# A change to a kernel

A Trainium2 kernel in raw Bass. Each change is traced through the code before it is run; then its result is given, and at the end why.

## The inputs

From the reference program:

~~~python
kernel_name = 'mk_seq_preln_d2_jaxref_r8_c53f82'
~~~

The reference program's inputs, by name, type and shape:

~~~text
L0_attn_x: float32 [2, 1024, 256]
L0_attn_Wq: float32 [256, 256]
L0_attn_Wk: float32 [256, 256]
L0_attn_Wv: float32 [256, 256]
L0_attn_Wo: float32 [256, 256]
L0_ffn_weight: float32 [256, 256]
L0_ffn_gamma: float32 [256]
L0_ffn_beta: float32 [256]
L0_ffn_ln_weight: float32 [256]
L0_ffn_ln_bias: float32 [256]
L1_attn_W_Q: float32 [16, 256, 128]
L1_attn_W_K: float32 [16, 256, 128]
L1_attn_W_V: float32 [16, 256, 128]
L1_attn_W_O: float32 [16, 128, 256]
L1_attn_b_Q: float32 [16, 128]
L1_attn_b_K: float32 [16, 128]
L1_attn_b_V: float32 [16, 128]
L1_attn_b_O: float32 [256]
L1_ffn_gate_weight: float32 [64, 256]
L1_ffn_Wg: float32 [64, 176, 256]
L1_ffn_Wu: float32 [64, 176, 256]
L1_ffn_Wd: float32 [64, 256, 176]
L1_ffn_Sg: float32 [352, 256]
L1_ffn_Su: float32 [352, 256]
L1_ffn_Sd: float32 [256, 352]
~~~

## The kernel

This version passes the check below. Parts that the changes do not touch are left out, as marked.

~~~python
from contextlib import ExitStack
import numpy as np
import concourse.bass as bass
from concourse import mybir
F32 = mybir.dt.float32
F16 = mybir.dt.float16
BF16 = mybir.dt.bfloat16
U32 = mybir.dt.uint32
ALU = mybir.AluOpType
ACT = mybir.ActivationFunctionType
AX = mybir.AxisListType
ds = bass.ds
P = 128
B, S, D = 2, 1024, 256
T = B * S
NT = T // P
BT = S // P
DC = D // P
# ... lines 19 to 23 left out
E, M, C = 64, 176, 96
MH = M // 2
K, NG, TG = 6, 8, 3
# ... lines 27 to 31 left out
OOB = 65536
ZD = 24
def constants():
# ... lines 35 to 42 left out
    before = (np.arange(P)[:, None] < np.arange(P)[None, :]).astype(np.float32)
    iota = np.broadcast_to(np.arange(C, dtype=np.float32), (P, C))
    token = np.arange(T, dtype=np.float32).reshape(NT, P).T
    last = np.where(np.arange(P) == C - 1, OOB, -T).astype(np.float32)[:, None]
# ... lines 47 to 51 left out
def build(nc, t_in, out):
    g = Prog()
    with ExitStack() as ctx:
        def sb(name, shape, dt=F32, c=ctx):
            return c.enter_context(nc.sbuf_tensor(name, shape, dt))
        made = {}
        def sem(name):
            if name not in made:
                made[name] = ctx.enter_context(nc.semaphore(name))
            return made[name]
        g.sb, g.sem, g.t = sb, sem, t_in
        g.bank = [ctx.enter_context(nc.psum_tensor(f"bank{i}", [P, 2, 512], F32)) for i in range(4)]
        g.x = sb("x", [P, NT, D])
        g.identf = sb("identf", [P, P])
# ... lines 66 to 73 left out
        g.lrows = nc.dram_tensor("last_rows", (E, D), F32, kind="Internal").ap()
# ... lines 75 to 98 left out
def load(nc, g):
    s_x, s_c, s_v = g.sem("ld_x"), g.sem("ld_const"), g.sem("ld_cast")
    with ExitStack() as c:
        maskf = g.sb("maskf", [P, P], F32, c)
        with nc.Block() as block:
            @block.sync
            def _(sp):
                sp.dma_start(g.identf[:, :], g.t["c_ident"]).then_inc(s_c, 16)
                sp.dma_start(maskf[:, :], g.t["c_mask"]).then_inc(s_c, 16)
                sp.dma_start(g.x[:, :, :], g.t["x"].rearrange("b (n p) d -> p (b n) d", p=P)).then_inc(s_x, 16)
            @block.gpsimd
            def _(pool):
                pool.memset(g.zero[:, :], 0.0)
            @block.vector
            def _(dve):
                dve.wait_ge(s_c, 32)
                dve.tensor_copy(g.identh[:, :], g.identf[:, :]).then_inc(s_v, 1)
                dve.tensor_copy(g.identb[:, :], g.identf[:, :]).then_inc(s_v, 1)
                dve.tensor_copy(g.maskb[:, :], maskf[:, :]).then_inc(s_v, 1)
                dve.wait_ge(s_x, 16)
                dve.wait_ge(s_v, 3)
def norm(nc, g, tag, kind, loads=None, pool_work=None):
    s_sq, s_ch = [g.sem(f"{tag}_{n}") for n in ("sqrt", "chain")]
    s_st, s_ag, s_xn, s_tr = [g.sem(f"n_{n}") for n in ("stats", "aggr", "xn", "tr")]
# ... lines 123 to 126 left out
    with ExitStack() as c:
# ... lines 128 to 135 left out
        with nc.Block() as block:
            def evac(eng, p):
                eng.wait_ge(s_tr, N0 // 2 + p + 1)
                for c_ in range(DC):
# ... lines 140 to 147 left out
                    elif kind == "ffn":
                        ins = eng.activation(dst, src, ACT.Identity, bias=g.lnb[:, c_:c_ + 1],
                                             scale=g.lnw[:, c_:c_ + 1])
# ... lines 151 to 154 left out
            def _(dve):
# ... lines 156 to 161 left out
                if tag == "n0":
                    for t in range(NT):
                        dve.bn_stats(st[:, t, :], g.x[:, t, :]).then_inc(s_st, 1)
                for t in range(NT):
                    if tag == "n0":
                        dve.wait_ge(s_st, N0 + t + 1)
# ... lines 168 to 188 left out
                for t in range(NT):
                    dve.tensor_scalar(xn[:, t, :], g.x[:, t, :], g.mean[:, t:t + 1], g.rstd[:, t:t + 1],
                                      ALU.subtract, ALU.mult).then_inc(s_xn, 1)
# ... lines 192 to 203 left out
            def _(act):
                for lv in range(levels):
                    act.wait_ge(s_ch, 3 if lv == 0 else 11)
                    act.activation(sq[:, :], ve, ACT.Sqrt).then_inc(s_sq, 1)
                if kind == "split":
                    for p in range(NT // 2):
                        act.wait_ge(s_tr, N0 // 2 + p + 1)
                        for c_ in range(DC):
                            act.activation(g.xs[0][:, c_, p * 256:(p + 1) * 256],
                                           g.bank[p % 2][:, 0, c_ * 256:(c_ + 1) * 256], ACT.Copy).then_inc(s_hi, 1)
                else:
                    for p in range(0, NT // 2, 2):
                        evac(act, p)
            @block.tensor
            def _(pe):
                for p in range(NT // 2):
                    pe.wait_ge(s_xn, N0 + 2 * p + 2)
                    if p >= 2:
                        pe.wait_ge(s_ev[p % 2], N0 // 4 + p // 2)
                    for c_ in range(DC):
                        for j in range(2):
                            ins = pe.transpose(g.bank[p % 2][:, 0, (2 * c_ + j) * P:(2 * c_ + j + 1) * P],
                                               xn[:, 2 * p + j, c_ * P:(c_ + 1) * P], g.identf[:, :])
                    ins.then_inc(s_tr, 1)
            @block.gpsimd
            def _(pool):
                if pool_work:
                    pool_work(pool)
            @block.sync
            def _(sp):
                if loads:
                    loads(sp)
                if kind == "keep":
                    xv = g.xrows.rearrange("(n p) d -> p n d", p=P)
                    for q in range(4):
                        sp.wait_ge(s_xn, N0 + 4 * q + 4)
                        sp.dma_start(xv[:, 4 * q:4 * q + 4, :], xn[:, 4 * q:4 * q + 4, :]).then_inc(s_kept, 16)
                    sp.wait_ge(s_kept, 64)
# ... lines 242 to 246 left out
def ffn_weights(g, c):
    s_in, s_scale, s_ab, s_all, s_sg = [g.sem(f"fw_{n}") for n in ("in", "scale", "absmax", "all", "sign")]
# ... lines 249 to 265 left out
    def scaled(dve):
        dve.wait_ge(s_all, 1)
        dve.tensor_scalar(gam[:, :], gam[:, :], am[:, 1:2], None, ALU.mult).then_inc(s_scale, 1)
# ... lines 269 to 287 left out
def l0_qkv(nc, g, sign, absmax, all_reduce, scaled):
    w, rope = g.w0, g.rope
    s_mm, s_sw = g.sem("q0_mm"), g.sem("q0_scaled")
    s_rot, s_v, s_add, s_hi, s_lo = [g.sem(f"q0_{n}") for n in ("rot", "v", "add", "hi", "lo")]
    with ExitStack() as c:
        rot = [g.sb(f"rot{i}", [P, 2, 2 * D], F32, c) for i in range(2)]
        with nc.Block() as block:
            @block.tensor
            def _(pe):
                pe.wait_ge(s_sw, 1)
                for t in range(NT):
                    if t >= 2:
                        pe.wait_ge(s_rot, t - 1)
                        pe.wait_ge(s_v, t - 1)
                    for half in range(2):
                        cols = slice(0, 512) if half == 0 else slice(512, 768)
                        for c_ in range(DC):
                            ins = pe.matmul(g.bank[2 * half + t % 2][:, 0, 0:cols.stop - cols.start],
                                            g.xT[:, c_, t * P:(t + 1) * P], w[:, c_, cols],
                                            start=(c_ == 0), stop=(c_ == DC - 1))
                    ins.then_inc(s_mm, 1)
            @block.vector
            def _(dve):
                absmax(dve)
                dve.tensor_scalar(w[:, :, D:2 * D], w[:, :, D:2 * D], float(DH0) ** -0.5, None,
                                  ALU.mult).then_inc(s_sw, 1)
# ... lines 314 to 322 left out
                for t in range(NT):
                    dve.wait_ge(s_mm, t + 1)
                    ps = g.bank[t % 2][:, 0, :]
# ... lines 326 to 343 left out
            def _(pool):
                all_reduce(pool)
                for t in range(NT):
                    pool.wait_ge(s_rot, t + 1)
                    r = rot[t % 2]
                    pool.tensor_tensor(r[:, 0, :], r[:, 0, :], r[:, 1, :], ALU.add).then_inc(s_add, 1)
            @block.scalar
            def _(act):
                sign(act)
                for t in range(NT):
                    act.wait_ge(s_mm, t + 1)
                    hs = slice(t // BT * H, (t // BT + 1) * H)
                    act.activation(g.v0[:, hs, t % BT, :], g.bank[2 + t % 2][:, 0, 0:D].rearrange(
                        "p (h d) -> p h d", d=DH0), ACT.Copy).then_inc(s_v, 1)
                    act.wait_ge(s_add, t + 1)
                    r = rot[t % 2][:, 0, :].rearrange("p (q h d) -> p q h d", q=2, h=H)
                    for q in range(2):
                        ins = act.activation(g.qk[:, hs, t % BT, q, 0:DH0], r[:, q], ACT.Copy)
                    ins.then_inc(s_hi, 1)
def l0_attention(nc, g, w_begin, w_split, w_load, w_store):
# ... lines 364 to 383 left out
    with ExitStack() as c:
# ... lines 385 to 407 left out
        with nc.Block() as block:
# ... lines 409 to 481 left out
            def max_scores(pe, t, m, s):
# ... lines 483 to 487 left out
                ps = s1_place(t)
                keys = kT[s].rearrange("p t d -> p (t d)")
                for c4 in range(-(-(i + 1) // 4)):
                    w_ = min(4, i + 1 - 4 * c4) * P
                    diag = c4 == i // 4
# ... lines 493 to 563 left out
            def _(act):
                def zt_copy(q):
                    act.wait_ge(pv_ready, q + 2)
                    act.activation(zts[:, :], zT, ACT.Copy).then_inc(zt_out, 1)
                def pair(which, p, n0, s0):
                    for h in range(2):
                        n, s = n0 + h, s0 + h
                        for k in range(BT):
                            act.wait_ge(st_ready, n * BT + (k + 1))
                            if which != "first" and h == 0 and k == 0:
                                act.wait_ge(pv_ready, p)
                            kb = ORDER[k]
                            act.activation(pT[s][:, off[kb]:off[kb + 1]], ST[k % 2][:, 0:(BT - kb) * P],
                                           ACT.Exp).then_inc(e_ready, 1)
                            if which != "first" and h * BT + k == ZT_STEP:
                                zt_copy(p - 1)
                all_pairs(act, pair)
                zt_copy(NP - 1)
# ... lines 582 to 618 left out
def l1_weights(g, c):
# ... lines 620 to 622 left out
    parts = [g.sb(f"pw_part{i}", [P, 2, DC * 3 * P], F16, c) for i in range(2)]
    scale = g.sb("pw_scale", [P, 1], F32, c)
# ... lines 625 to 630 left out
    def begin(pool):
        pool.memset(scale[:, :], float(DH1) ** -0.5).then_inc(s_set, 1)
        pool.wait_ge(s_set, 1)
    def split(pool, q):
        n, at = width(q), done(q)
        pool.wait_ge(s_in[q % 2], 16 * (q // 2 + 1))
        if q < H:
            wq = w[q % 2].rearrange("p (c n) -> p c n", c=DC)[:, :, 0:P]
            pool.tensor_tensor(wq, wq, scale[:, :].unsqueeze(2).to_broadcast([P, DC, P]), ALU.mult).then_inc(s_split, 1)
# ... lines 640 to 643 left out
        pool.tensor_copy(parts[q % 2][:, 0, 0:n], w[q % 2][:, 0:n]).then_inc(s_split, 1)
        pool.wait_ge(s_split, at + 1)
        pool.tensor_tensor(parts[q % 2][:, 1, 0:n], w[q % 2][:, 0:n], parts[q % 2][:, 0, 0:n],
                           ALU.subtract).then_inc(s_split, 1)
    def load(sp, q):
        if q >= 2:
            sp.wait_ge(s_split, done(q - 1))
        src = g.t["wqkv1"][q].rearrange("p c n -> p (c n)") if q < H else \
            g.t["wo1"][:, 2 * (q - H):2 * (q - H) + 2, :].rearrange("p h n -> p (h n)")
        sp.dma_start(w[q % 2][:, 0:width(q)], src).then_inc(s_in[q % 2], 16)
    def store(sp, q):
        sp.wait_ge(s_split, done(q + 1))
        out = g.w1h[q] if q < H else g.wo1h[:, :, (q - H) * 2 * D:(q - H + 1) * 2 * D].rearrange("a p n -> p a n")
        sp.dma_start(out, parts[q % 2][:, :, 0:width(q)]).then_inc(g.s_parts[q % 2], 16)
    return begin, split, load, store
LAG = 5
PSCALE = 32768.0
NCH = 6
def l1_fetch(g, eng, n, par, first):
    sem = g.sem("a1_w_first") if first else g.sem(f"a1_w{par}")
# ... lines 664 to 666 left out
def l1_attention(nc, g, b):
    PREP = {0: 0, 1: 1, 3: 2, 4: 3, 6: 4, 7: 5}
    NBUF = 4
# ... lines 670 to 678 left out
    def all_heads(eng, head):
# ... lines 680 to 683 left out
        head(eng, N0 + H - 1, 1, "last")
    def steps(which):
        return range(BT + (LAG + 1 if which == "last" else 0))
# ... lines 687 to 690 left out
    with ExitStack() as c:
        probs = [g.sb(f"a1{b}_p{i}", [P, max(blocks[i::NBUF]) * P], F32, c) for i in range(NBUF)]
        parts = [g.sb(f"a1{b}_ph{i}", [P, 2 * max(blocks[i::NBUF]) * P], F16, c) for i in range(NBUF)]
# ... lines 694 to 727 left out
        def prep_hi(act, k, par, n):
# ... lines 729 to 734 left out
            else:
                act.activation(prep_dst(k, par, 0), G_ps[k % 2], ACT.Copy).then_inc(g_hi, 1)
        def prep_lo(dve, k, par, n):
            dve.wait_ge(g_hi, n * NCH + (k + 1))
            if k < 4:
                ins = dve.scalar_tensor_tensor(prep_dst(k, par, 1), G_ps[k % 2], g.bias[par][:, k // 2:k // 2 + 1],
                                               prep_dst(k, par, 0), ALU.add, ALU.subtract)
# ... lines 742 to 744 left out
        def prep_due(which, j):
            if j > BT - 1 and which == "last":
# ... lines 747 to 749 left out
            return None if which == "last" or j - 1 not in PREP else (PREP[j - 1], False)
# ... lines 751 to 756 left out
        with nc.Block() as block:
            @block.sync
            def _(sp):
                for n in range(N0, N0 + H):
                    for j in range(BT):
                        w_ = 2 * blocks[j] * P
                        sp.wait_ge(p_lo, n * BT + (j + 1))
                        if n * BT + j >= NBUF:
                            sp.wait_ge(v_done, n * BT + (j + 1 - NBUF))
                        sp.dma_start_transpose(turned[j % NBUF][:, 0:2 * blocks[j], :],
                                               parts[j % NBUF][:, 0:w_]).then_inc(pt_in[j % NBUF], 16)
            @block.gpsimd
            def _(pool):
                def next_weights(n, par):
# ... lines 771 to 774 left out
                    pool.tensor_tensor(g.bias[par][:, :], g.bqk[:, ds(hb, 1), :].rearrange("p o q -> p (o q)"),
                                       g.bscale[:, :], ALU.mult).then_inc(b_ready, 1)
                    l1_fetch(g, pool, hb, par, False)
                def head(eng, n, par, which, more):
                    for j in range(BT):
# ... lines 780 to 782 left out
                        eng.tensor_tensor(rinv[:, par, j:j + 1], rinv[:, par, j:j + 1], g.pscale[:, :],
                                          ALU.mult).then_inc(r_ready, 1)
# ... lines 785 to 789 left out
                for par in range(2):
                    head(pool, N0 + H - 2 + par, par, "last", b + 1 < B)
            @block.tensor
            def _(pe):
# ... lines 794 to 801 left out
                def scores(eng, n, par, at_start, j):
# ... lines 803 to 808 left out
                    ps = S_ps[j % 4]
                    for c4 in range(-(-nb // 4)):
                        w_ = min(4, nb - 4 * c4) * P
                        diag = c4 == i // 4
                        for a, k_ in PARTS:
                            ins = eng.matmul(ps[:, c4 * 512:c4 * 512 + w_], qT[par][a][:, i * P:(i + 1) * P],
                                             kT[par][k_][:, c4 * 512:c4 * 512 + w_],
                                             start=(a, k_) == PARTS[0],
                                             stop=(a, k_) == PARTS[-1] and not diag)
                        if diag:
                            ins = eng.matmul(ps[:, i * P:(i + 1) * P], g.identb[:, :], g.maskb[:, :],
# ... lines 820 to 837 left out
                def head(eng, n, par, which):
                    for j in steps(which):
                        if j + 1 < BT:
                            scores(eng, n, par, which == "first" and b == 0, j + 1)
                        elif j + 1 == BT and which != "last":
                            scores(eng, n + 1, 1 - par, False, 0)
                        if j in PREP and which != "last":
# ... lines 845 to 857 left out
            def _(act):
                for k in range(NCH):
                    prep_hi(act, k, 0, N0)
                def head(eng, n, par, which):
                    for j in steps(which):
                        if (e := earlier(which, j, LAG + 1)) is not None and e[0] in (3, 7):
# ... lines 864 to 866 left out
                            eng.activation(z_dst(nn, jj // 4, 0), z_src, ACT.Copy,
                                           scale=1.0 / PSCALE).then_inc(z_hi, 1)
# ... lines 869 to 879 left out
                        if (e := earlier(which, j, 1)) is not None:
# ... lines 881 to 886 left out
                            eng.activation(parts[slot][:, 0:w_], probs[slot][:, 0:w_], ACT.Copy,
                                           scale=rinv[:, p_, jj:jj + 1]).then_inc(p_hi, 1)
                all_heads(act, head)
            @block.vector
            def _(dve):
# ... lines 892 to 898 left out
                def head(eng, n, par, which):
                    for j in steps(which):
# ... lines 901 to 905 left out
                        if (e := earlier(which, j, LAG + 1)) is not None and e[0] in (3, 7):
# ... lines 907 to 910 left out
                            eng.scalar_tensor_tensor(z_dst(nn, half, 1), z_src, 1.0 / PSCALE,
                                                     z_dst(nn, half, 0), ALU.mult,
# ... lines 913 to 915 left out
                        elif j + 1 == BT and which != "last":
# ... lines 917 to 920 left out
                        if (e := earlier(which, j, 2)) is not None:
# ... lines 922 to 925 left out
                            eng.scalar_tensor_tensor(parts[slot][:, w_:2 * w_], probs[slot][:, 0:w_],
                                                     rinv[:, p_, jj:jj + 1], parts[slot][:, 0:w_],
                                                     ALU.mult, ALU.subtract).then_inc(p_lo, 1)
                all_heads(dve, head)
def proj_out1(nc, g, b):
    PARTS = [(0, 0), (0, 1), (1, 0)]
    s_mm, s_add, s_bo, s_bv, s_c = [g.sem(f"o1_{n}") for n in ("mm", "add", "bo", "bv_part", "const")]
    N0 = b * BT
    with nc.Block() as block:
        @block.tensor
        def _(pe):
            if b == 0:
                pe.wait_ge(s_bv, 2)
                for h in range(H):
                    for a, w_ in PARTS:
                        ins = pe.matmul(g.bank[0][:, 0, 0:D], g.bvp[:, a, h:h + 1].to_broadcast([P, P]),
                                        g.wo1p[w_][:, h, :], start=(h == 0 and (a, w_) == PARTS[0]),
                                        stop=(h == H - 1 and (a, w_) == PARTS[-1]))
                ins.then_inc(s_bv, 1)
            for n in range(BT):
                if n >= 2:
                    pe.wait_ge(s_add, N0 + n - 1)
                for h in range(H):
                    for a, w_ in PARTS:
                        ins = pe.matmul(g.bank[2 + n % 2][:, 0, 0:D], g.z[a][:, h, n * P:(n + 1) * P],
                                        g.wo1p[w_][:, h, :], start=(h == 0 and (a, w_) == PARTS[0]),
                                        stop=(h == H - 1 and (a, w_) == PARTS[-1]))
                ins.then_inc(s_mm, 1)
        @block.vector
        def _(dve):
            if b == 0:
                dve.tensor_copy(g.bvp[:, 0, :], g.bv[:, :]).then_inc(s_bv, 1)
                dve.wait_ge(s_bv, 1)
                dve.tensor_tensor(g.bvp[:, 1, :], g.bv[:, :], g.bvp[:, 0, :], ALU.subtract).then_inc(s_bv, 1)
                dve.wait_ge(s_bv, 3)
                dve.tensor_tensor(g.bo[:, :], g.bank[0][:, 0, 0:D], g.bo[:, :], ALU.add).then_inc(s_c, 1)
            for n in range(BT):
                t = b * BT + n
                dve.wait_ge(s_mm, N0 + n + 1)
                dve.wait_ge(s_bo, N0 + n + 1)
                dve.tensor_tensor(g.x[:, t, :], g.bank[2 + n % 2][:, 0, 0:D], g.x[:, t, :],
                                  ALU.add).then_inc(s_add, 1)
                if n:
                    dve.wait_ge(s_add, N0 + n)
                    dve.bn_stats(g.stats[:, t - 1, :], g.x[:, t - 1, :])
            dve.wait_ge(s_add, N0 + BT)
            dve.bn_stats(g.stats[:, b * BT + BT - 1, :], g.x[:, b * BT + BT - 1, :])
        @block.gpsimd
        def _(pool):
            pool.wait_ge(s_c, 1)
            for n in range(BT):
                pool.tensor_tensor(g.x[:, b * BT + n, :], g.x[:, b * BT + n, :], g.bo[:, :],
                                   ALU.add).then_inc(s_bo, 1)
def proj_out0(nc, g):
    s_t, s_c, s_mm, s_add, s_z = [g.sem(f"o0_{n}") for n in ("turn", "copy", "mm", "add", "z")]
    with ExitStack() as c:
        g.z = g.sb("z0", [P, NT, D], F32, c)
        zT = [g.sb(f"o0_zT{i}", [P, DC, P], F32, c) for i in range(2)]
        with nc.Block() as block:
            @block.tensor
            def _(pe):
                def out(n):
# ... lines 988 to 993 left out
                    ins.then_inc(s_mm, 1)
                for n in range(NT):
# ... lines 996 to 998 left out
                    for k in range(DC):
                        ins = pe.transpose(g.bank[n % 2][:, 0, k * P:(k + 1) * P],
                                           g.z[:, n, k * P:(k + 1) * P], g.identf[:, :])
# ... lines 1002 to 1006 left out
            def _(dve):
                def add(n):
                    dve.wait_ge(s_mm, n + 1)
                    dve.tensor_tensor(g.x[:, n, :], g.bank[2 + n % 2][:, 0, 0:D], g.x[:, n, :],
                                      ALU.add).then_inc(s_add, 1)
# ... lines 1012 to 1014 left out
                for n in range(NT):
                    dve.wait_ge(s_t, n + 1)
                    if n >= 2:
                        dve.wait_ge(s_mm, n - 1)
                    dve.tensor_copy(zT[n % 2][:, :, :], g.bank[n % 2][:, 0, 0:DC * P].rearrange(
                        "p (k q) -> p k q", k=DC)).then_inc(s_c, 1)
                    if n:
                        add(n - 1)
                    if n >= 2:
                        row_stats(n - 2)
                add(NT - 1)
# ... lines 1026 to 1028 left out
            def _(act):
                for t in range(NT):
                    b0 = t // BT
                    src = g.zl[:, b0 * H:(b0 + 1) * H, (t % BT) * DH0:(t % BT + 1) * DH0]
                    act.activation(g.z[:, t, :].rearrange("p (h d) -> p h d", d=DH0), src,
                                   ACT.Copy).then_inc(s_z, 1)
def l0_ffn(nc, g):
    s_mm, s_bt, s_add = [g.sem(f"f0_{n}") for n in ("mm", "beta", "add")]
    with nc.Block() as block:
        @block.tensor
        def _(pe):
            for t in range(NT):
                if t >= 4:
                    pe.wait_ge(s_add, t - 3)
                for c_ in range(DC):
                    ins = pe.matmul(g.bank[t % 4][:, 0, 0:D], g.xT[:, c_, t * P:(t + 1) * P], g.wf[:, c_, :],
                                    start=(c_ == 0), stop=(c_ == DC - 1))
                ins.then_inc(s_mm, 1)
        @block.gpsimd
        def _(pool):
            for t in range(NT):
                pool.tensor_tensor(g.x[:, t, :], g.x[:, t, :], g.beta[:, :], ALU.add).then_inc(s_bt, 1)
        @block.vector
        def _(dve):
            for t in range(NT):
                dve.wait_ge(s_mm, t + 1)
                dve.wait_ge(s_bt, t + 1)
                dve.tensor_tensor(g.x[:, t, :], g.bank[t % 4][:, 0, 0:D], g.x[:, t, :], ALU.add).then_inc(s_add, 1)
                if t:
                    dve.wait_ge(s_add, t)
                    dve.bn_stats(g.stats[:, t - 1, :], g.x[:, t - 1, :])
            dve.wait_ge(s_add, NT)
            dve.bn_stats(g.stats[:, NT - 1, :], g.x[:, NT - 1, :])
def l1_buffers(nc, g, c2):
    g.wsplit = [g.sb(f"wsplit{i}", [P, 2, DC, 3 * P], F16, c2) for i in range(2)]
    g.xs = [g.sb(f"x_part{a}", [P, DC, T], F16, c2) for a in range(2)]
    g.vs = [[g.sb(f"v_part{i}{a}", [P, BT, P], F16, c2) for a in range(2)] for i in range(2)]
    g.z = [g.sb(f"z1_part{a}", [P, H, S], F16, c2) for a in range(2)]
    g.wo1p = [g.sb(f"wo1_part{a}", [P, H, D], F16, c2) for a in range(2)]
    g.bqk = g.sb("bqk1", [P, H, 2], F32, c2)
    g.bv = g.sb("bv1", [P, H], F32, c2)
    g.bias = [g.sb(f"bias{i}", [P, 2], F32, c2) for i in range(2)]
    g.bscale = g.sb("bscale", [P, 2], F32, c2)
    g.pscale = g.sb("p_scale", [P, 1], F32, c2)
    g.bo = g.sb("bo1", [P, D], F32, c2)
    g.bvp = g.sb("bv_part", [P, 2, H], F16, c2)
# ... lines 1075 to 1084 left out
    def scales(pool):
        pool.memset(g.bscale[:, 0:1], float(DH1) ** -0.5).then_inc(s_set, 1)
        pool.memset(g.bscale[:, 1:2], 1.0).then_inc(s_set, 1)
        pool.memset(g.pscale[:, :], PSCALE).then_inc(s_set, 1)
        pool.wait_ge(s_set, 3)
        pool.wait_ge(s_in, 48)
        for n in range(2):
            pool.tensor_tensor(g.bias[n][:, :], g.bqk[:, n, :], g.bscale[:, :], ALU.mult).then_inc(b_ready, 1)
    return loads, scales
XB = 16
XG = 4
XP = 10
def moe(nc, g, out):
    with ExitStack() as c:
        g.xT = g.sb("xT1", [P, DC, T], F32, c)
        g.wk = g.sb("wk", [P, NT, 8], F32, c)
        g.src = g.sb("src", [C, E], U32, c)
        g.dst = g.sb("dst", [C, E], U32, c)
        g.wovT = g.sb("wovT", [E, T], F32, c)
        with ExitStack() as c1:
            g.xn = g.sb("xn", [P, NT, D], F32, c)
            norm(nc, g, "n3", "keep")
        with ExitStack() as c2:
            g.wgu = [g.sb(f"wgu{i}", [P, DC, 2 * M], F32, c2) for i in range(XP)]
# ... lines 1109 to 1117 stand in the diff
    sd = g.sb("sd", [P, NMS, D], F32, c)
    before = g.sb("before", [P, P], F32, c)
    beforeb = g.sb("beforeb", [P, P], BF16, c)
    onesb = g.sb("onesb", [P, P], BF16, c)
    iota = g.sb("iota", [P, C], F32, c)
    token = g.sb("token", [P, NT], F32, c)
    last = g.sb("last", [P, 1], F32, c)
    ph = [g.sb(f"at_slot{i}", [P, NT, C], F16, c) for i in range(2)]
    eh = [g.sb(f"at_expert{i}", [P, NT, 2, E], F16, c) for i in range(2)]
# ... lines 1127 to 1131 left out
    oh = g.sb("onehot", [P, K, NT, E], BF16, c)
# ... lines 1133 to 1141 left out
    v = g.sb("v", [P, K, NT], F32, c)
# ... lines 1143 to 1146 left out
    s_gu, s_sil, s_h, s_dn, s_add = [g.sem(f"r_{n}") for n in ("gu", "silu", "h", "down", "add")]
# ... lines 1148 to 1150 left out
    g.s_wgu = [g.sem(f"x_wgu{i}") for i in range(XB // 2)]
# ... lines 1152 to 1158 left out
    with nc.Block() as block:
        @block.sync
        def _(sp):
            for dst, name in ((gate, "gate"), ):
                sp.dma_start(dst[:, :, :], g.t[name].rearrange("(c p) n -> p c n", p=P)).then_inc(s_in, 16)
            sp.dma_start(before[:, :], g.t["c_before"]).then_inc(s_in, 16)
            sp.dma_start(iota[:, :], g.t["c_iota"]).then_inc(s_in, 16)
            sp.dma_start(token[:, :], g.t["c_token"]).then_inc(s_in, 16)
            sp.dma_start(last[:, :], g.t["c_last"]).then_inc(s_in, 16)
            sp.dma_start(sgu[:, :, :], g.t["sgu"]).then_inc(s_w, 16)
            for i, (m, w_) in enumerate(SM):
                sp.dma_start(sd[0:w_, i, :], g.t["sd"][m:m + w_, :]).then_inc(s_w, 16)
            for e in range(XP):
                sp.dma_start(g.wgu[e][:, :, :], g.t["wgu"][e]).then_inc(g.s_wgu[e // 2], 16)
                sp.dma_start(g.wd[e][:, :, :], g.t["wd"][e]).then_inc(g.s_wgu[e // 2], 16)
        gu_steps = [(q, m) for q in range(NQ) for m in range(NMS)]
        @block.tensor
        def _(pe):
# ... lines 1177 to 1217 left out
            for q in range(NQ):
                if q >= 2:
                    pe.wait_ge(s_we, q - 1)
                for j in range(4):
                    ins = pe.transpose(g.bank[2 + q % 2][0:E, 1, j * P:(j + 1) * P], msc[:, 4 * q + j, :],
                                       g.identf[:, :])
                ins.then_inc(s_wt, 1)
            for k in range(K):
# ... lines 1226 to 1231 left out
                for t in range(NT):
                    ins = pe.matmul(g.bank[0][0:C, 1, 0:2 * E], ph[k % 2][:, t, :],
                                    eh[k % 2][:, t, :, :].rearrange("p a e -> p (a e)"),
                                    start=(k == 0 and t == 0), stop=(k == K - 1 and t == NT - 1))
                ins.then_inc(s_used, 1)
            for t in range(2 * K + 2, NT):
                shared_down(t)
        @block.scalar
        def _(act):
            act.wait_ge(s_ex, 1)
            act.activation(sc[:, :, :], tmp[:, :, :], ACT.Exp).then_inc(s_ex, 1)
            for n in range(len(gu_steps)):
                act.wait_ge(s_gu, n + 1)
                if n >= 2:
                    act.wait_ge(s_h, n - 1)
                w_ = SM[gu_steps[n][1]][1]
                act.activation(sg[n % 2][0:w_, :], g.bank[2][0:w_, n % 2, :], ACT.Silu).then_inc(s_sil, 1)
            for q in range(NQ):
                act.wait_ge(s_wt, q + 1)
                act.activation(g.wovT[:, q * 512:(q + 1) * 512], g.bank[2 + q % 2][0:E, 1, :],
                               ACT.Copy).then_inc(s_we, 1)
        @block.vector
        def _(dve):
# ... lines 1255 to 1260 left out
            def shared_sum(t):
                dve.wait_ge(s_dn, t + 1)
                dve.tensor_tensor(g.x[:, t, :], down_bank(t), g.x[:, t, :], ALU.add).then_inc(s_add, 1)
            done = 0
            def shared(upto):
                nonlocal done
                while done < upto:
# ... lines 1268 to 1270 left out
                    dve.tensor_tensor(hT[0:w_, m, q * 512:(q + 1) * 512], g.bank[3][0:w_, done % 2, :],
                                      sg[done % 2][0:w_, :], ALU.mult).then_inc(s_h, 1)
# ... lines 1273 to 1283 left out
            chained(dve.tensor_reduce(rs, sc[:, :, :], AX.X, ALU.add))
            chained(dve.reciprocal(rs, rs))
            chained(dve.tensor_tensor(sc[:, :, :], sc[:, :, :], rs.unsqueeze(2).to_broadcast([P, NT, E]), ALU.mult))
# ... lines 1287 to 1296 left out
            for k in range(TG):
                chained(dve.tensor_tensor(gmask[:, min(k, 1)], gid, gif[:, :, k:k + 1].to_broadcast([P, NT, NG]),
                                          ALU.is_equal))
                if k:
                    chained(dve.tensor_tensor(gmask[:, 0], gmask[:, 0], gmask[:, 1], ALU.add))
            chained(dve.tensor_tensor(msc.rearrange("p t (a b) -> p (t a) b", b=GS),
                                      sc.rearrange("p t (a b) -> p (t a) b", b=GS),
                                      gmask[:, 0].rearrange("p t a -> p (t a)").unsqueeze(2).to_broadcast(
                                          [P, NT * NG, GS]), ALU.mult))
            shared(4)
            for t in range(NT):
                ins = dve.max(g.wk[:, t, :], msc[:, t, :])
            chained(ins)
            for t in range(NT):
                ins = dve.max_index(gi[:, t, :], g.wk[:, t, :], msc[:, t, :])
# ... lines 1312 to 1315 left out
            for k in range(K):
                chained(dve.tensor_tensor(oh[:, k], eid, gif[:, :, k:k + 1].to_broadcast([P, NT, E]), ALU.is_equal))
                dve.nop().then_inc(s_oh, 1)
                if k:
                    chained(dve.tensor_tensor(mask[:, :, :], oh[:, 0] if k == 1 else mask[:, :, :], oh[:, k], ALU.add))
                shared(7 + k)
            for t in range(NT):
                chained(dve.tensor_tensor(cm[:, t + 1, :], cm[:, t, :], mask[:, t, :], ALU.add))
# ... lines 1324 to 1326 left out
            chained(dve.tensor_scalar(cnt[:, :], count, -1.0, None, ALU.add))
            chained(dve.scalar_tensor_tensor(msc[:, :, :], pos, C - 1.5, mask[:, :, :], ALU.is_gt, ALU.mult))
            chained(dve.tensor_tensor(msc[:, :, :], msc[:, :, :], sc[:, :, :], ALU.mult))
# ... lines 1330 to 1332 left out
            chained(dve.tensor_scalar(slot[:, :, :], pos, C - 1.5, float(OOB), ALU.is_gt, ALU.mult))
            chained(dve.tensor_tensor(tmp[:, :, :], tmp[:, :, :], slot[:, :, :], ALU.mult))
            chained(dve.tensor_scalar(slot[:, :, :], pos, float(C - 1), None, ALU.min))
            chained(dve.tensor_tensor(slot[:, :, :], slot[:, :, :], tmp[:, :, :], ALU.add))
            for k in range(K):
                chained(dve.tensor_tensor(tmp[:, :, :], slot[:, :, :], oh[:, k], ALU.mult))
                chained(dve.tensor_reduce(v[:, k, :], tmp[:, :, :], AX.X, ALU.add))
# ... lines 1340 to 1345 left out
            dve.wait_ge(s_used, K)
            dve.tensor_copy(g.src[:, :], picked[:, 0, :])
            chained(dve.tensor_copy(dtmp[:, 0, :], picked[:, 0, :]))
            chained(dve.scalar_tensor_tensor(dtmp[:, 0, :], picked[:, 1, :], float(T), dtmp[:, 0, :],
                                             ALU.mult, ALU.add))
            chained(dve.tensor_scalar(dtmp[:, 1, :], picked[:, 1, :], 0.5, float(OOB), ALU.is_lt, ALU.mult))
            chained(dve.scalar_tensor_tensor(dtmp[:, 0, :], dtmp[:, 1, :], last[0:C, 0:1], dtmp[:, 0, :],
                                             ALU.add, ALU.add))
            chained(dve.tensor_copy(g.dst[:, :], dtmp[:, 0, :]))
            for t in range(2 * K, NT):
                shared_sum(t)
        @block.gpsimd
        def _(pool):
            pool.wait_ge(s_in, 80)
            for k in range(K):
                pool.wait_ge(s_oh, k + 1)
                if k >= 2:
                    pool.wait_ge(s_used, k - 1)
                pool.tensor_tensor(eh[k % 2][:, :, 0, :], oh[:, k], token[:, :].unsqueeze(2).to_broadcast(
# ... lines 1365 to 1371 stand in the diff
    xeT = [g.sb(f"x_T{i}", [P, 2, DC, C], F32, c) for i in range(2)]
    sg = [g.sb(f"x_sg{i}", [MH, 2, C], F32, c) for i in range(2)]
    h = [g.sb(f"x_h{i}", [MH, 2, C], F32, c) for i in range(2)]
    orow = [g.sb(f"x_o{i}", [C, XG, D], F32, c) for i in range(XB // XG)]
    NR = XB // XG
    s_row = [g.sem(f"x_row{i}") for i in range(NR)]
    s_out = [g.sem(f"x_out{i}") for i in range(NR)]
    s_t, s_tc, s_gu, s_sil, s_h, s_dn, s_o = [g.sem(f"x_{n}") for n in ("t", "tc", "gu", "silu", "h", "down", "o")]
    ROWS_IN = XG * 16
    s_scat = [g.sem(f"x_scatter{i}") for i in range(NR)]
    s_free = g.sem("x_out_free")
    with nc.Block() as block:
        @block.sync
        def _(sp):
            for e in range(XP, XB):
                sp.dma_start(g.wgu[e][:, :, :], g.t["wgu"][e]).then_inc(g.s_wgu[e // 2], 16)
                sp.dma_start(g.wd[e][:, :, :], g.t["wd"][e]).then_inc(g.s_wgu[e // 2], 16)
            with sp.Fori(1, E // XB) as i:
                for s in range(XB):
                    sp.wait_ge(s_dn, i * XB + (s - XB + 3))
                    sp.dma_start(g.wgu[s][:, :, :], g.t["wgu"][ds(i * XB + s, 1), :, :, :].rearrange(
# ... lines 1393 to 1398 stand in the diff
                pool.indirect_dma_start(out=rows[e % XB // XG][:, e % XG, :], out_offset=None, in_=g.xrows,
                                        in_offset=bass.IndirectOffsetOnAxis(ap=g.src[:, e:e + 1], axis=0),
                                        bounds_check=T - 1, oob_is_err=False).then_inc(s_row[e % XB // XG], 16)
            for e in range(XB):
                gather(e)
            for e in range(E):
                pool.wait_ge(s_o, e + 3)
                pool.indirect_dma_start(out=g.krows, out_offset=bass.IndirectOffsetOnAxis(
                    ap=g.dst[:, e:e + 1], axis=0), in_=orow[e % XB // XG][:, e % XG, :], in_offset=None,
                    bounds_check=K * T - 1, oob_is_err=False).then_inc(s_scat[e % XB // XG], 16)
                if e >= XG and e % XG == 2:
                    done = e // XG - 1
                    pool.wait_ge(s_scat[done % NR], ROWS_IN * (done // NR + 1))
                    pool.nop().then_inc(s_free, 1)
                if e + XB < E:
                    pool.wait_ge(s_t, e // 2 + 1)
                    gather(e + XB)
            for i in range(NR):
                pool.wait_ge(s_scat[i], ROWS_IN * (E // XB))
        @block.tensor
        def _(pe):
            def turn_pair(p_num, s):
                if s % XG == 0:
                    pe.wait_ge(s_row[s // XG], p_num * (2 * ROWS_IN // XB) + (ROWS_IN - ROWS_IN * s // XB))
                pe.wait_ge(s_tc, p_num + 1)
                b_ = g.bank[0][:, (s // 2) % 2, :]
                for a in range(2):
                    for c_ in range(DC):
                        o = (a * DC + c_) * C
                        ins = pe.transpose(b_[:, o:o + C], rows[s // XG][:, (s + a) % XG, c_ * P:(c_ + 1) * P],
                                           g.identf[0:C, 0:C])
                ins.then_inc(s_t, 1)
            def gu(e, s, half_e):
                pe.wait_ge(s_tc, half_e + 3)
                pe.wait_ge(g.s_wgu[s // 2], e * (64 // XB) + (64 - 64 // XB * s))
# ... lines 1434 to 1449 left out
            turn_pair(0, 0)
            gu(0, 0, 0)
            def one_pass(i, more):
                for s in range(XB):
                    if s % 2 == 0 and (more or s + 2 < XB):
                        turn_pair(i * (XB // 2) + (s // 2 + 1), (s + 2) % XB)
                    if more or s + 1 < XB:
                        gu(i * XB + (s + 1), (s + 1) % XB, i * (XB // 2) + (s + 1) // 2)
                    down(i * XB + s, s)
# ... lines 1459 to 1464 stand in the diff
            def one_pass(i, more):
                for s in range(XB):
                    if s % 2 == 0 and (more or s + 2 < XB):
                        step_turn(i * (XB // 2) + (s // 2 + 1), (s + 2) % XB)
                    if more or s + 1 < XB:
                        step_expert(i * XB + (s + 1), (s + 1) % XB)
                    step_down(i, i * XB + s, s)
            with eng.Fori(0, E // XB - 1) as i:
                one_pass(i, True)
            one_pass(E // XB - 1, False)
        @block.scalar
        def _(act):
            act.nop().then_inc(s_o, 2)
            for i in range(NR):
                act.nop().then_inc(s_out[i], 16)
            act.nop().then_inc(s_free, NR)
# ... lines 1481 to 1484 left out
                    "p (m c) -> p m c", c=C), ACT.Silu).then_inc(s_sil, 1)
            def out_rows(i, e, s):
                act.wait_ge(s_dn, e + 3)
                if s % XG == 0:
                    act.wait_ge(s_out[s // XG], i * 16 + 16)
                    act.wait_ge(s_free, i * NR + (s // XG + 1))
                act.activation(orow[s // XG][:, s % XG, :], g.bank[2][0:C, s % 2, 0:D], ACT.Copy).then_inc(s_o, 1)
                if s % XG == XG - 1:
                    act.wait_ge(s_o, e + 3)
# ... lines 1494 to 1501 stand in the diff
            dve.nop().then_inc(s_h, 2)
            def turned(p_num, s):
                dve.wait_ge(s_t, p_num + 1)
                dve.wait_ge(s_gu, p_num * 2 + 2)
                dve.tensor_copy(xeT[(s // 2) % 2].rearrange("p a c n -> p (a c n)"),
                                g.bank[0][:, (s // 2) % 2, 0:2 * DC * C]).then_inc(s_tc, 1)
            def product(e, s):
                dve.wait_ge(s_sil, e + 1)
                dve.wait_ge(s_dn, e + 1)
# ... lines 1511 to 1563 stand in the diff
    from concourse import mybir as _mybir
    from concourse.bass_utils import run_bass_kernel_spmd as _run
    a = {k: _np.asarray(v) for k, v in inputs.items()}
    host = {
        "x": a["L0_attn_x"],
        "wqkv0": _np.concatenate([a["L0_attn_Wq"].T, a["L0_attn_Wk"].T, a["L0_attn_Wv"].T], axis=1),
        "wo0": a["L0_attn_Wo"].T,
        "ffn_w": a["L0_ffn_weight"].T,
        "gamma": a["L0_ffn_gamma"],
# ... lines 1573 to 1598 left out
~~~

## The check

Each version is built for the chip and then run in the instruction-level simulator with its race detector on. The run must end, and the outputs must be finite and agree with the reference within bounds. A version can fail by a data race, a semaphore race, a deadlock, NaN or inf, wrong values, a read of memory that it has not written, or a refusal by the build. The simulator fills memory that was never written with NaN and refuses most reads of bytes that still belong to an earlier tile. The race detector takes semaphore waits and drains, with what follows from them, as order. Queue order serves between TensorE's matmuls and transposes, except in the row-tile case below; on another engine it does not order a compute instruction's write after an earlier compute instruction's read, whatever the distance. It also counts as data races, when nothing orders them, two engines on one PSUM bank and 32-partition quadrant, reads included; two matmuls from different row tiles of one tiling mode into one bank and quadrant; and two Pool instructions in which different Q7 cores both read or both write the same 16 partitions, the cores being counted from each operand's start partition. A wait on an engine's compute instruction covers its earlier compute instructions. Most reads of SBUF or PSUM bytes last written under another tensor's name are refused, padding included.

## Change 1, to the kernel above

~~~diff
--- before.py
+++ after.py
@@ -1109,9 +1109,9 @@
             g.wd = [g.sb(f"wd{i}", [MH, 2, D], F32, c2) for i in range(XP)]
             with ExitStack() as c3:
                 router(nc, g, c3)
-            experts(nc, g, c2)
-        with ExitStack() as c4:
-            combine(nc, g, c4, out)
+            with ExitStack() as c4:
+                parts = combine(g, c4, out)
+            experts(nc, g, c2, *parts)
 def router(nc, g, c):
     gate = g.sb("gate", [P, DC, E], F32, c)
     sgu = g.sb("sgu", [P, DC, 2 * MS], F32, c)
@@ -1365,7 +1365,7 @@
                     [P, NT, E]), ALU.mult).then_inc(s_eh, 1)
                 pool.tensor_scalar(eh[k % 2][:, :, 1, :], oh[:, k], float(k + 1), None, ALU.mult).then_inc(s_eh, 1)
             pool.wait_ge(g.s_zero, 16 * ZD)
-def experts(nc, g, c):
+def experts(nc, g, c, c_load, c_matmul, c_weigh, c_store):
     g.wgu += [g.sb(f"wgu{i}", [P, DC, 2 * M], F32, c) for i in range(XP, XB)]
     g.wd += [g.sb(f"wd{i}", [MH, 2, D], F32, c) for i in range(XP, XB)]
     rows = [g.sb(f"x_rows{i}", [C, XG, D], F32, c) for i in range(XB // XG)]
@@ -1393,6 +1393,10 @@
                         "o p c n -> (o p) c n")).then_inc(g.s_wgu[s // 2], 16)
                     sp.dma_start(g.wd[s][:, :, :], g.t["wd"][ds(i * XB + s, 1), :, :, :].rearrange(
                         "o p c n -> (o p) c n")).then_inc(g.s_wgu[s // 2], 16)
+            for i in range(NR):
+                sp.wait_ge(s_scat[i], ROWS_IN * (E // XB))
+                sp.wait_ge(s_out[i], 16 * (E // XB) + 16)
+            c_load(sp)
         @block.gpsimd
         def _(pool):
             def gather(e):
@@ -1459,6 +1463,7 @@
             with pe.Fori(0, E // XB - 1) as i:
                 one_pass(i, True)
             one_pass(E // XB - 1, False)
+            c_matmul(pe)
         def walk(eng, step_turn, step_expert, step_down):
             step_turn(0, 0)
             step_expert(0, 0)
@@ -1494,8 +1499,7 @@
                     act.dma_start(g.lrows[ds(e - (XG - 1), XG), :].rearrange("(o e) d -> o e d", o=1),
                                   orow[s // XG][C - 1:C, :, :]).then_inc(s_out[s // XG], 16)
             walk(act, lambda p_num, s: None, silu, out_rows)
-            for i in range(NR):
-                act.wait_ge(s_out[i], 16 * (E // XB) + 16)
+            c_store(act)
         @block.vector
         def _(dve):
             dve.nop().then_inc(s_tc, 2)
@@ -1511,53 +1515,56 @@
                 dve.tensor_tensor(h[s % 2][:, :, :], g.bank[1][0:MH, s % 2, 2 * C:4 * C].rearrange(
                     "p (m c) -> p m c", c=C), sg[s % 2][:, :, :], ALU.mult).then_inc(s_h, 1)
             walk(dve, turned, product, lambda i, e, s: None)
-def combine(nc, g, c, out):
+            c_weigh(dve)
+def combine(g, c, out):
     NB = 8
+    KD = 3
     rows = [g.sb(f"c_rows{i}", [P, K, D], F32, c) for i in range(NB)]
     last = g.sb("c_last", [E, D], F32, c)
+    diag = g.sb("c_diag", [P, NT, K - KD, P], F32, c)
     s_g = [g.sem(f"c_load{i}") for i in range(NB)]
-    s_acc, s_st, s_l, s_mm = g.sem("c_acc"), g.sem("c_store"), g.sem("c_last"), g.sem("c_mm")
+    s_acc, s_st, s_l, s_mm, s_dg, s_xs = [g.sem(f"c_{n}") for n in ("acc", "store", "last", "mm", "diag", "sum")]
     ov = out.rearrange("b (n p) d -> p (b n) d", p=P)
     kv = g.krows.rearrange("(k n p) d -> p n k d", n=NT, p=P)
-    STEPS = K + 1
-    with nc.Block() as block:
-        @block.scalar
-        def _(act):
-            act.dma_start(last[:, :], g.lrows).then_inc(s_l, 16)
-            for t in range(NT):
-                if t >= NB:
-                    act.wait_ge(s_acc, STEPS * ((t - NB) // 2 * 2 + 2))
-                act.dma_start(rows[t % NB][:, :, :], kv[:, t, :, :]).then_inc(s_g[t % NB], 16)
-        @block.tensor
-        def _(pe):
-            pe.wait_ge(s_l, 16)
-            for t in range(NT):
-                if t >= 4:
-                    pe.wait_ge(s_acc, STEPS * ((t - 4) // 2 * 2 + 2))
-                pe.matmul(g.bank[t % 4][:, 0, 0:D], g.wovT[:, t * P:(t + 1) * P], last[:, :], start=True,
-                          stop=True).then_inc(s_mm, 1)
-        @block.vector
-        def _(dve):
-            for t0 in range(0, NT, 2):
-                for t in (t0, t0 + 1):
-                    dve.wait_ge(s_g[t % NB], 16 * (t // NB + 1))
-                for k in range(STEPS):
-                    for a, t in enumerate((t0, t0 + 1)):
-                        if k:
-                            dve.wait_ge(s_acc, STEPS * t0 + 2 * k + a - 1)
-                        if k < K:
-                            ins = dve.scalar_tensor_tensor(g.x[:, t, :], rows[t % NB][:, k, :], g.wk[:, t, k:k + 1],
-                                                           g.x[:, t, :], ALU.mult, ALU.add)
-                        else:
-                            dve.wait_ge(s_mm, t + 1)
-                            ins = dve.tensor_tensor(g.x[:, t, :], g.bank[t % 4][:, 0, 0:D], g.x[:, t, :], ALU.add)
-                        ins.then_inc(s_acc, 1)
-        @block.sync
-        def _(sp):
-            for t in range(NT):
-                sp.wait_ge(s_acc, STEPS * (t // 2 * 2 + 2))
-                sp.dma_start(ov[:, t, :], g.x[:, t, :]).then_inc(s_st, 16)
-            sp.wait_ge(s_st, 16 * NT)
+    def load(sp):
+        sp.dma_start(last[:, :], g.lrows).then_inc(s_l, 16)
+        for t in range(NT):
+            if t >= NB:
+                sp.wait_ge(s_xs, t - NB + 1)
+            sp.dma_start(rows[t % NB][:, :, :], kv[:, t, :, :]).then_inc(s_g[t % NB], 16)
+    def matmul(pe):
+        pe.wait_ge(s_l, 16)
+        for t in range(NT):
+            if t >= 4:
+                pe.wait_ge(s_xs, t - 3)
+            ps = g.bank[t % 4][:, 0, 0:D]
+            pe.matmul(ps, g.wovT[:, t * P:(t + 1) * P], last[:, :], start=True, stop=False)
+            pe.wait_ge(s_g[t % NB], 16 * (t // NB + 1))
+            pe.wait_ge(s_dg, t + 1)
+            for k in range(KD, K):
+                ins = pe.matmul(ps, diag[:, t, k - KD, :], rows[t % NB][:, k, :], start=False, stop=(k == K - 1))
+            ins.then_inc(s_mm, 1)
+    def weigh(dve):
+        for t in range(NT):
+            dve.wait_ge(s_g[t % NB], 16 * (t // NB + 1))
+            for k in range(KD):
+                if k:
+                    dve.wait_ge(s_acc, KD * t + k)
+                dve.scalar_tensor_tensor(g.x[:, t, :], rows[t % NB][:, k, :], g.wk[:, t, k:k + 1],
+                                         g.x[:, t, :], ALU.mult, ALU.add).then_inc(s_acc, 1)
+            dve.wait_ge(s_acc, KD * (t + 1))
+            dve.wait_ge(s_mm, t + 1)
+            dve.tensor_tensor(g.x[:, t, :], g.bank[t % 4][:, 0, 0:D], g.x[:, t, :], ALU.add).then_inc(s_xs, 1)
+    def store(act):
+        for t in range(NT):
+            for k in range(KD, K):
+                ins = act.activation(diag[:, t, k - KD, :], g.identf[:, :], ACT.Copy, scale=g.wk[:, t, k:k + 1])
+            ins.then_inc(s_dg, 1)
+        for t in range(NT):
+            act.wait_ge(s_xs, t + 1)
+            act.dma_start(ov[:, t, :], g.x[:, t, :]).then_inc(s_st, 16)
+        act.wait_ge(s_st, 16 * NT)
+    return load, matmul, weigh, store
 def kernel(**inputs):
     import numpy as _np
     import concourse.bacc as _bacc
~~~

### Trace

1. Hunks in order.
 - `moe`: `combine` is now called inside `with ExitStack() as c4`, and that stack closes before `experts` runs. `experts` receives four closures.
 - `experts` signature: takes `c_load, c_matmul, c_weigh, c_store`.
 - SP block: after the weight loop it waits on `s_scat[i]` and `s_out[i]`, then calls `c_load(sp)`.
 - PE: `c_matmul(pe)` follows the last pass.
 - ACT: the final four waits on `s_out[i]` are removed, and `c_store(act)` stands there.
 - DVE: `c_weigh(dve)` follows `walk`.
 - `combine`: becomes an allocator plus closures. It adds `diag` [P, 16, 3, 128] F32 and semaphores `c_diag` and `c_sum`. k = 0..2 goes to DVE, k = 3..5 goes to PE through diagonal matrices, PSUM banks are `t % 4`, and the output store moves to ACT.

2. Lifetime of the combine buffers. `c4` closes before `experts` allocates from `c2`. The bytes per partition of the `c4` tensors, taken from a base X, are:
 - `c_rows` 8 × 6·256·4 = 8 × 6144 = 49152, so [0, 49152).
 - `c_last` 256·4 = 1024, so [49152, 50176).
 - `diag` 16·3·128·4 = 24576, so [50176, 74752), which is 1536 per t.

3. `experts` allocates from the same base, since `c3` and `c4` are both closed:
 - wgu 10..15: 6 × 2816 = 16896, up to 16896.
 - wd 10..15: 6 × 2048 = 12288, up to 29184.
 - x_rows: 4 × 4096, up to 45568.
 - xeT: 2 × 1536, up to 48640.
 - sg: 2 × 768, up to 50176.
 - h: 2 × 768, up to 51712.
 - orow: 4 × 4096, up to 68096.
 The sets alias. `c_rows` lies over weights, x_rows, xeT and half of the sg span. `c_last` lies over the rest of sg. `diag[:, 0]` lies over h exactly. `diag[:, 1..11]` spans 51712..68608 and so lies over orow0..orow3. Orow0 is [51712, 55808), met by t = 1, 2, 3. Orow3 is [64000, 68096), met by t = 9, 10, 11. The growth over the experts' own total is 74752 − 68096 = 6656 bytes, which is small.

4. Is the `c_rows`/`c_last` overwrite ordered? SP waits `s_scat[i] >= ROWS_IN * (E // XB)` = 64·4 = 256. Each group semaphore gets 4 scatters × 4 passes × 16 = 256, so this is the full count. `s_out[i] >= 80` is the nop's 16 plus four stores of 16, also full. The scatter of e = 63 was issued after `s_o >= 66`, which is ACT's copy of e = 63. That copy came after `s_dn >= 66`, the down matmul of 63, which followed DVE's product and PE's reads of xeT, weights and rows. All earlier users are therefore behind SP's waits. The krows and lrows reads are likewise after their writers' full counts. This part holds.

5. Does anything similar stand before ACT's writes to `diag`? `store(act)` begins with
 `ins = act.activation(diag[:, t, k - KD, :], g.identf[:, :], ACT.Copy, scale=g.wk[:, t, k:k + 1])`
 and has no wait of any kind ahead of it. The waits ACT has already passed must cover it.
 - t = 0 over h: ACT passed `s_dn >= e + 3` = 66 for e = 63, so PE has read both h buffers. This one closes.
 - t = 1..3 over orow0: its last users are the Pool scatters of e = 48..51 and ACT's own `act.dma_start(g.lrows[...], orow[0][C - 1:C, :, :])` of the last pass.

6. Count what ACT knows about those DMAs. In the last pass i = 3, at s = 0 it waits `s_out[0] >= 64`, which is the nop and three earlier stores. The fourth store, bringing 80, is not covered. At s = 0, 4, 8, 12 it waits `s_free >= 13, 14, 15, 16`. The semaphore starts at NR = 4, and Pool adds one per finished group (`done` = 0, 1, ...). Reaching 16 therefore means groups 0..11 have landed. Groups 12, 13, 14, 15, which are exactly the last uses of orow0..orow3, are not among them. Pool adds for groups 12..14 at e = 54, 58, 62, but no ACT wait asks for 17 or more. Group 15 is waited only by Pool's final loop and by SP.

7. Could another route order them? ACT's last waits are `s_dn >= 66`, silu's waits on PE (`s_gu`) and on DVE (`s_h`), and `s_o >= 66`, its own copy. PE's last waits go to `s_row`, `s_tc`, weights, the products and `s_o`, ACT's copies. The gathers that feed rows for e = 48..63 are issued at Pool's e = 32..47, before the scatters of 48..63, so `s_row` says nothing about those scatters. Issuing the lrows DMA on ACT's queue gives no completion either: the Trainium skill's DMA page says the data has landed, and hence the source been read, only once the full semaphore increment has arrived. The old block end and the four `s_out` waits supplied this order. Now only SP has it, and ACT does not wait on SP or on `s_g` before the `diag` writes.

8. Concrete end of run. ACT copies e = 63 into orow3, waits `s_o >= 66`, and issues the lrows read of orow3. Pool meanwhile issues the indirect scatter of e = 63 reading orow3 partitions 0..95. ACT then runs the diagonal activations. Those for t = 9..11 write [64000, 68608) on all 128 partitions, orow3 among them. The write in ACT and the two DMA reads have no order. The same holds for orow0..orow2. In time the reads may well be finished, but the detector judges by waits.

9. Remaining places.
 - PE bank reuse: the first matmul into bank 0 follows `s_l`, itself after SP's waits, so the ACT reads of bank 2 and DVE reads of banks 0 and 1 are behind it. For t >= 4, `s_xs >= t - 3` frees the bank exactly.
 - Accumulation: `start=True` on the wovT product, then three without, in one bank with no other open group. Shapes are [128,128] by [128,256], all fp32.
 - `s_dg` reaches t + 1 after its three activations. ACT does not need PE for this, so no cycle appears.
 - `c_rows` reuse: SP waits `s_xs >= t - 7`. That add follows `s_acc >= 3(t+1)` and `s_mm`, so both readers are done.
 - DVE chain: k waits `3t + k`, and the final add waits `3t + 3`. Counts match.
 - Store: `s_xs >= t + 1`, then 256 at the end.
 - Every `diag` byte PE reads was written under that name by ACT before `s_dg`, and `c_rows` by its DMA on all 128 partitions.

10. Weighing. No build refusal or wait cycle shows in the printed lines. The arithmetic is the same sum in another split. The certain fault is the unordered ACT write of `diag` over orow0..orow3 while the last scatters and lrows stores read them. It exists on every schedule as a missing wait. A corrupted or refused scatter read would be a possible consequence. The forecast is a data race report in SBUF.

Verdict before the run: it fails with a data race (chance of passing: 5 in 100).

### Result

The version failed with a data race.

~~~text
RaceCondition: Single-core race (core 0)
WRITE(c_diag) without proper synchronization with prior op READ(x_o0) that updates x_scatter0 to 208, but this WRITE only waited on x_scatter0 >= 192. The prior op is SDMA packets on SWDGE queue 0 (qPoolDynamic) engines 0,1,2,3,4,5,6,7,8,9,10,11,12,13,14,15 (#166 on engine 0).
Prior Instruction I-11234 :  PL DMACopy out=[dt.float32@choice_rows_set:[[256, 12288], [1, 256]]] in=[dt.float32@x_o0_set:[[1024, 96], [1, 256]], dt.uint32@dst_set+48:[[64, 96], [1, 1]], R[Pool_val_12287_11232]] queue=qPoolDynamic mode=Copy oob_is_err=False cce_op=AluOpType.bypass single_packet=False ant_dge_precooked=False  update:S[x_scatter0]+=16
Current Instruction I-12413 : ACT Activation out=[dt.float32@c_diag_set+384:[[6144, 128], [1, 128]]] in=[dt.float32@identf_set:[[128, 128], [1, 128]], 0, dt.float32@wk_set+11:[[128, 128], [1, 1]], 0] func=ActivationFunctionType.Copy 
~~~

## Trying a fix

Step 6 found this: ACT's `c_diag` write at element 384, `diag[:, 1, 0]`, holds only `x_scatter0 >= 192`, while the scatter of e = 48 reading `x_o0` brings 208. ACT needs the full counts, 256 on each `s_scat[i]` and 80 on each `s_out[i]`, before `c_store(act)`.

~~~diff
--- before.py
+++ after.py
@@ -1500,4 +1500,7 @@
                                   orow[s // XG][C - 1:C, :, :]).then_inc(s_out[s // XG], 16)
             walk(act, lambda p_num, s: None, silu, out_rows)
+            for i in range(NR):
+                act.wait_ge(s_scat[i], ROWS_IN * (E // XB))
+                act.wait_ge(s_out[i], 16 * (E // XB) + 16)
             c_store(act)
         @block.vector
~~~

Each group has 16 scatters and four stores, so 256 and 80 (with the nop's 16) are reached, and every DMA read of the four `orow` tensors then precedes the `diag` writes. No scatter or lrows store needs a later ACT instruction, so no cycle arises, and no space is added. The remaining risk is hidden: the `wovT` matmul contracts 64 rows and the `diag` matmuls 128 in one accumulation group. Chance of passing: 85 in 100.

The patched version passed the check.

The run confirms that the two full counts, awaited before `c_store(act)`, remove the race; it was not run on a chip. The patch cures the fault, but no run tests the `s_out` wait alone. It also holds back `diag` for t = 0 and 12 to 15, which avoid `orow`. Another place for the order is `store`: a wait there for `s_l >= 16` would carry it, since SP issues that load after both of its waits; this was not run.

## Why change 1 failed

The deciding rule is that a DMA's source stays in use until the compute engine that overwrites it knows the DMA's read complete, as by awaiting its full completion count itself or through a chain that reaches that engine; the Trainium skill's DMA page on completion semaphores supports it. Before the change there was no `diag`, and Pool's final `s_scat` waits and ACT's `s_out` waits stood before the block end that preceded `combine`. A chip could scatter diagonal values in place of expert rows, since the bytes really alias; that is not run.

The trace in hindsight. Steps 5 and 6 decided it, and they hold.

Step 3 is false in one detail: "half of the sg span". `c_rows` ends at 49152 and sg spans 48640 to 50176, so 512 of 1536 bytes are covered, a third. Step 7 leaves out Pool's final waits, which covered the scatters before the old block end. Step 9 is also false where it gives all shapes as [128,128] by [128,256]: the first product takes `g.wovT` and `last`, which have E = 64 partitions, so it is [64,128] by [64,256]. The verdict rests on none of these, and the patched version passes with that accumulation group as it is.

The result settles the aliasing of `diag` and `orow0`. The second pair in steps 5 and 8, the last `g.lrows` stores reading `orow`, is not settled by the message, which names only the scatter; the patched version awaits both, so its pass does not tell them apart. The pass also supports step 4's SP waits for `c_rows` and `c_last`, in the simulator only.

To carry over. When a change closes one buffer stack before another allocates and merges their blocks, lay out both sets in bytes and check, for each write that lands on old bytes and not only the first write to the new buffer, that every earlier use of those bytes is ordered before it. Where a compute engine overwrites the source of a DMA, that engine must know the DMA's read complete, as by the DMA's full count awaited by that engine or through a chain that reaches it. A wait held by another engine does not serve unless something carries it over.
